# A change to a kernel

A Trainium2 kernel in raw Bass. Each change is traced through the code before it is run; then its result is given, and at the end why.

## The inputs

From the reference program:

~~~python
kernel_name = 'mk_adj_preln_d4_adj_r2_0ea17b'
~~~

The reference program's inputs, by name, type and shape:

~~~text
x: float32 [8, 1024, 128]
adj: float32 [8, 1024, 1024]
nodemask: float32 [8, 1024]
L0_gnn_epsilon: float32 []
L0_gnn_W1: float32 [128, 512]
L0_gnn_b1: float32 [512]
L0_gnn_rms_weight: float32 [512]
L0_gnn_W2: float32 [512, 128]
L0_gnn_b2: float32 [128]
L1_gnn_W_rel: float32 [128, 128]
L1_gnn_b_rel: float32 [128]
L1_gnn_W_root: float32 [128, 128]
L1_gnn_ln_gamma: float32 [128]
L1_gnn_ln_beta: float32 [128]
L2_gnn_weight: float32 [128, 128]
L2_gnn_bias: float32 [128]
L3_gnn_weight: float32 [5, 128, 128]
L3_gnn_w_ih: float32 [384, 128]
L3_gnn_w_hh: float32 [384, 128]
L3_gnn_b_ih: float32 [384]
L3_gnn_b_hh: float32 [384]
~~~

## The kernel

This version passes the check below. Parts that the changes do not touch are left out, as marked.

~~~python
from contextlib import ExitStack
import concourse.bass as bass
from concourse import mybir
ALU = mybir.AluOpType
ACT = mybir.ActivationFunctionType
F32 = mybir.dt.float32
F32R = mybir.dt.float32r
F16 = mybir.dt.float16
BF16 = mybir.dt.bfloat16
F8 = mybir.dt.float8e4
U16 = mybir.dt.uint16
P = 128
EPS_LN = 1e-5
EPS_RMS = 1e-6
HSCALE = 1024.0
AHEAD = {"gru": 0, "front": 1, "next": 2}
HEAD_ADJ = 4
SP_ORDER = [
    "front adj 4, front adj 5, front adj 6, front adj 7, next adj 0, gru mask, gru store 0",
    "gru store 1, next adj 1, next adj 2, next adj 3, next x",
]
PE_ORDER = [
    "gru agg 0 0 0, front adj 4 0, front adj 4 1, gru agg 0 0 1, front adj 5 0, front adj 5 1",
    "gru agg 0 1 0, gru agg 0 1 1, front adj 6 0, front adj 6 1, gru hn 0 0, gru r 0 0",
    "gru z 0 0, gru in 0 0, front adj 7 0, front adj 7 1, gru hn 0 1, gru r 0 1",
    "front turn0 0, gru z 0 1, front turn0 1, front gather 0 0 0, front gather 0 0 1",
    "gru hT 0 0, gru in 0 1, front gather 0 0 2, front gather 0 0 3, front gather 0 1 0",
    "front gather 0 1 1, front gather 0 1 2, front gather 0 1 3, gru agg 1 0 0, gru agg 1 0 1",
    "front mlp1 0, gru hT 0 1, gru hn 1 0, front mlp1 1, gru agg 1 1 0, gru agg 1 1 1",
    "front mlp1 2, gru r 1 0, front mlp1 3, front hidT 0, gru z 1 0, gru in 1 0, gru hn 1 1",
    "front hidT 1, front mlp1 4, gru r 1 1, front mlp1 5, gru z 1 1, front mlp2 0",
    "front hidT 2, gru hT 1 0, gru in 1 1, front hidT 3, front mlp1 6, gru agg 2 0 0",
    "front mlp1 7, gru agg 2 0 1, gru hT 1 1, front mlpT 0, front mlp2 1, front hidT 4",
    "gru agg 2 1 0, front hidT 5, gru agg 2 1 1, front mlpT 1, front mlp2 2, front hidT 6",
    "gru hn 2 0, gru r 2 0, front hidT 7, gru z 2 0, gru in 2 0, front mlpT 2, front mlp2 3",
    "gru hn 2 1, front mlpT 3, gru r 2 1, gru z 2 1, gru hT 2 0, gru in 2 1, gru agg 3 0 0",
    "gru agg 3 0 1, gru hT 2 1, gru hn 3 0, gru agg 3 1 0, gru agg 3 1 1, gru r 3 0",
    "gru z 3 0, gru in 3 0, front turn1 0, front turn1 1, gru hn 3 1, gru r 3 1, gru z 3 1",
    "front gather 1 0 0, front gather 1 0 1, gru hT 3 0, gru in 3 1, front gather 1 0 2",
    "front gather 1 0 3, gru agg 4 0 0, front gather 1 1 0, gru agg 4 0 1, gru hT 3 1",
    "front gather 1 1 1, front gather 1 1 2, gru agg 4 1 0, gru agg 4 1 1, front gather 1 1 3",
    "front conv 1 0, front conv 1 1, front convT 1 0, front convT 1 1, gru hn 4 0, gru r 4 0",
    "gru z 4 0, gru in 4 0, gru hn 4 1, gru r 4 1, gru z 4 1, gru in 4 1, gru hT 4 0",
    "front gather 2 0 0, front gather 2 0 1, front gather 2 0 2, front gather 2 0 3",
    "gru hT 4 1, front gather 2 1 0, front gather 2 1 1, front gather 2 1 2",
    "front gather 2 1 3, front conv 2 0, front conv 2 1, front convT 2 0, front convT 2 1",
    "next adj 0 0, next adj 0 1, next adj 1 0, next adj 1 1, next adj 2 0, next adj 2 1",
    "next adj 3 0, next adj 3 1, front h0T 0, front h0T 1",
]
ACT_ORDER = [
    "front adj 4 0, front adj 4 1, front adj 5 0, front adj 5 1, gru agg 0 0, front adj 6 0",
    "front adj 6 1, gru agg 0 1, gru r 0 0, front input 0, front adj 7 0, front adj 7 1",
    "gru z 0 0, gru 1-z 0 0, gru n 0 0, gru r 0 1, gru hT 0 0, gru z 0 1, gru 1-z 0 1",
    "gru n 0 1, front gather 0 0, front gather 0 1, gru hT 0 1, front square 0",
    "front square 1, gru agg 1 0, front sigmoid 0, front sigmoid 1, gru agg 1 1",
    "front square 2, gru r 1 0, front hidT 0, front square 3, gru z 1 0, gru 1-z 1 0",
    "front hidT 1, front sigmoid 2, gru n 1 0, front square 4, gru r 1 1, front square 5",
    "front sigmoid 3, front hidT 2, gru hT 1 0, front mlp2 0, gru z 1 1, gru 1-z 1 1",
    "front hidT 3, gru n 1 1, front square 6, front sigmoid 4, front square 7, gru hT 1 1",
    "front sigmoid 5, front mlp2 1, front hidT 4, front sigmoid 6, front hidT 5",
    "front sigmoid 7, gru agg 2 0, front hidT 6, gru agg 2 1, front mlp2 2, gru r 2 0",
    "front hidT 7, gru z 2 0, gru 1-z 2 0, gru n 2 0, front mlp2 3, gru r 2 1, gru hT 2 0",
    "gru z 2 1, gru 1-z 2 1, gru n 2 1, gru hT 2 1, front relu1, gru agg 3 0, gru r 3 0",
    "gru agg 3 1, gru z 3 0, front input 1, gru 1-z 3 0, front turn1 0, gru n 3 0",
    "front turn1 1, gru r 3 1, gru hT 3 0, gru z 3 1, gru 1-z 3 1, gru n 3 1, gru hT 3 1",
    "front gather 1 0, gru agg 4 0, front gather 1 1, front conv 1 0, gru agg 4 1",
    "front conv 1 1, gru r 4 0, gru z 4 0, gru 1-z 4 0, gru n 4 0, gru r 4 1, front input 2",
    "gru z 4 1, gru 1-z 4 1, gru n 4 1, front gather 2 0, front gather 2 1, front conv 2 0",
    "front conv 2 1, next adj 0 0, next adj 0 1, next adj 1 0, next adj 1 1, next adj 2 0",
    "next adj 2 1, front h0relu 0, front h0relu 1, next adj 3 0, next adj 3 1, front h0n 0",
    "front h0n 1, front h0T 0, front h0T 1",
]
DVE_ORDER = [
    "front edge 4, front stats 0, front adj 4 0, front adj 4 1, front var 0, front edge 5",
    "front adj 5 0, front adj 5 1, front norm 0, gru agg 0 0, front adj 6 0, front adj 6 1",
    "gru agg 0 1, front edge 6, gru rhn 0 0, front input 0, front adj 7 0, front adj 7 1",
    "gru narg 0 0, front edge 7, front turn0 0, gru zn 0 0, gru h 0 0, gru rhn 0 1",
    "front turn0 1, gru hT 0 0, gru narg 0 1, gru zn 0 1, gru h 0 1, front sum 0",
    "front gather 0 0, front sum 1, front gather 0 1, front mlp1 0, gru hT 0 1, front mlp1 1",
    "front msq 0, front rms 0, gru agg 1 0, front rms 1, front mlp1 2, gru agg 1 1",
    "front mlp1 3, gru rhn 1 0, front hidT 0, front msq 1, gru narg 1 0, front rms 2",
    "front mlp1 4, front hidT 1, front mlp1 5, gru zn 1 0, front rms 3, front msq 2",
    "gru h 1 0, gru rhn 1 1, front hidT 2, gru hT 1 0, gru narg 1 1, front rms 4",
    "front mlp1 6, gru zn 1 1, front hidT 3, gru h 1 1, front mlp1 7, front rms 5",
    "front mlpT 0, front msq 3, gru hT 1 1, front rms 6, front hidT 4, front hidT 5",
    "front rms 7, front mlpT 1, gru agg 2 0, front hidT 6, gru agg 2 1, gru rhn 2 0",
# ... lines 87 to 93 left out
    "gru narg 4 0, front norm 3, gru zn 4 0, gru h 4 0, front input 2, gru rhn 4 1",
    "gru narg 4 1, gru hT 4 0, gru zn 4 1, gru h 4 1, front gather 2 0, gru hT 4 1",
    "front gather 2 1, front convT 2 0, front convT 2 1, next edge 0, front stats 4",
    "next adj 0 0, next adj 0 1, next edge 1, front var 4, next adj 1 0, next adj 1 1",
    "next edge 2, front norm 4, next adj 2 0, next adj 2 1, next edge 3, next adj 3 0",
    "next adj 3 1, front h0n 0, front h0n 1",
]
POOL_ORDER = [
    "front power 0, gru zh 0 0, gru zh 0 1, gru split 1 0, front rms 0, gru split 1 1",
# ... lines 103 to 107 left out
    "front split 0 0, front split 0 1",
]
def adj_preln_kernel(nc, t_in, out):
    x, adj, nodemask = t_in["x"], t_in["adj"], t_in["nodemask"]
    B, N, D = x.shape
    H = t_in["W1"].shape[1]
    L = t_in["WlT"].shape[0]
    KT = N // P
    HB = H // P
    CH = 512
    NC = N // CH
    TC = CH // P
# ... lines 120 to 122 left out
    with ctx:
        def sb(name, shape, dt):
            return ctx.enter_context(nc.sbuf_tensor(name, shape, dt))
        def pb(name):
            return ctx.enter_context(nc.psum_tensor(name, [P, CH], F32))
        per = {}
        def sem(name, per_graph):
            s = ctx.enter_context(nc.semaphore(name))
            per[s.name] = per_graph
            return s
        def nth(signal, g, k):
            value = g * per[signal.name] + k
            return max(value, 0) if isinstance(value, int) else value
        def held(eng, value):
            return value if isinstance(value, int) else eng.to_reg(value)
        adjT_hi = sb("adjT_hi", [P, KT, N], F32R)
        adjT_lo = sb("adjT_lo", [P, KT, N], F32R)
        edges_next = sb("edges_next", [P, KT, N], F8)
        edges = sb("edges", [P, KT, N], F8)
        adj_rows = sb("adj_rows", [P, 2, N], F32)
        xf = sb("xf", [P, KT, D], F32)
        xg = sb("xg", [P, KT, D], F32)
        fn_hi = sb("fn_hi", [P, KT, D], F32R)
        fn_lo = sb("fn_lo", [P, KT, D], F32R)
# ... lines 147 to 163 left out
        NB = H + HB * D + 3 * D + G3
# ... lines 165 to 171 left out
        cols = sb("cols", [P, 16], F32)
        mask = sb("mask", [P, KT], F32)
        stats = sb("stats", [P, KT, 6], F32)
# ... lines 175 to 188 left out
        R_IH, R_L = NB, NB + G3
        O_W1, O_W2, O_REL = 0, H, H + HB * D
        O_ROOT, O_L2 = O_REL + D, O_REL + 2 * D
        O_HH, O_G = O_REL + 3 * D, NB
        def w(o, n=P):
            return w_hi[:, o:o + n], w_lo[:, o:o + n]
        B2, BREL, BL2, BIR, BIZ, BIN, BHR, BHZ, BHN, EPSC, BR, BZ, NEG_BZ = range(13)
        def col(k):
            return cols[:, k:k + 1]
        bank = [pb(f"bank{i}") for i in range(8)]
        P_R, P_Z, P_HN, P_IN = bank[0], bank[1], bank[2], bank[3]
        P_S = bank[4:6]
        P_T = bank[0:2]
        P_F = bank[6:8]
# ... lines 203 to 208 left out
        setup_done = sem("setup_done", 0)
        adj_in = [sem(f"adj_in{i}", 16 * KT // 2) for i in range(2)]
        x_in = sem("x_in", 16)
        mask_in = sem("mask_in", 16)
        out_stored = sem("out_stored", 32)
        adj_turned = sem("adj_turned", 2 * KT)
        adj_hi_done = sem("adj_hi_done", 2 * KT)
        adj_lo_done = sem("adj_lo_done", 2 * KT)
        edges_done = sem("edges_done", KT)
        edges_taken = sem("edges_taken", 1)
        bn_done = sem("bn_done", 5)
# ... lines 220 to 232 left out
        ag_done = sem("ag_done", 6)
# ... lines 234 to 255 left out
        x3_done = sem("x3_done", 2)
# ... lines 257 to 260 left out
        h_new = sem("h_new", 2 * L + 2)
# ... lines 262 to 277 left out
        def run(eng, order, stages, prepare=lambda: None):
            steps = [step.split() for line in order for step in line.split(", ")]
            def go(g, parts):
                for part, name, *k in steps:
                    if part in parts:
                        stages[name](g + AHEAD[part], *map(int, k))
            go(-2, ("next",))
            prepare()
            go(-1, ("front", "next"))
            go(0, ("gru", "front", "next"))
            with eng.Fori(1, B - 2) as g:
                go(g, ("gru", "front", "next"))
            go(B - 2, ("gru", "front"))
            go(B - 1, ("gru",))
        @block.sync
        def _(sp):
            def load_x(f):
                count = held(sp, nth(x3_done, f, 0))
                sp.wait_ge(setup_done, 1)
                sp.wait_ge(x3_done, count)
                sp.dma_start(xf[:, :, :], x[f, :, :].rearrange("(t p) d -> p t d", p=P)
                             ).then_inc(x_in, 16)
            def load_adj(f, t):
                count = held(sp, nth(adj_turned, f, 2 * t - 2))
                sp.wait_ge(setup_done, 1)
                sp.wait_ge(adj_turned, count)
                count = held(sp, nth(edges_done, f, t - 1))
                sp.wait_ge(setup_done, 1)
                sp.wait_ge(edges_done, count)
                sp.dma_start(adj_rows[:, t % 2, :], adj[f, t * P:(t + 1) * P, :]
                             ).then_inc(adj_in[t % 2], 16)
            def load_mask(g):
                count = held(sp, nth(out_done, g, 0))
                sp.wait_ge(setup_done, 1)
                sp.wait_ge(out_done, count)
                sp.dma_start(mask[:, :], nodemask[g, :, :]).then_inc(mask_in, 16)
            def store(g, c):
                count = held(sp, nth(out_done, g, c + 1))
                sp.wait_ge(setup_done, 1)
                sp.wait_ge(out_done, count)
                sp.dma_start(out[g, c * CH:(c + 1) * CH, :].rearrange("(t p) d -> p t d", p=P),
                             xg[:, c * TC:(c + 1) * TC, :]).then_inc(out_stored, 16)
            run(sp, SP_ORDER, {"x": load_x, "adj": load_adj, "mask": load_mask, "store": store})
            sp.wait_ge(out_stored, nth(out_stored, B, 0))
        N_WLOADS = 16 * 18
        @block.tensor
        def _(pe):
            def product(ps, weight, moving, start, stop):
                (wh, wl), (mh, ml) = weight, moving
                pe.matmul(ps, wh, mh, start=start, stop=False)
                pe.matmul(ps, wl, mh, start=False, stop=False)
                return pe.matmul(ps, wh, ml, start=False, stop=stop)
            def turn(ps, tiles):
                for j, tile in enumerate(tiles):
                    last = pe.transpose(ps[:, j * P:(j + 1) * P], tile, ident[:, :])
                return last
            def adj_turn(f, t, q):
                pe.wait_ge(adj_in[t % 2], nth(adj_in[t % 2], f, 16 * (t // 2 + 1)))
                if t == 0:
                    pe.wait_ge(x3_done, nth(x3_done, f, q + 1 - 2))
                if t == HEAD_ADJ:
                    pe.wait_ge(h_new, nth(h_new, f, q + 1 - 12))
                pe.wait_ge(adj_lo_done, nth(adj_lo_done, f, 2 * t + q - 1))
                turn(P_F[q], [adj_rows[:, t % 2, (4 * q + j) * P:(4 * q + j + 1) * P]
                              for j in range(4)]).then_inc(adj_turned, 1)
            def h_turn0(f, c):
                pe.wait_ge(normed, nth(normed, f, 1))
                pe.wait_ge(adj_lo_done, nth(adj_lo_done, f, 2 * (KT - 1) + c + 1))
                turn(P_F[c], [c1[:, c * TC + j, :] for j in range(TC)]).then_inc(fn_turned, 1)
            def gather(f, layer, c, quarter):
                pe.wait_ge(fn_lo_done, nth(fn_lo_done, f, layer + 1))
                if layer == 0:
                    pe.wait_ge(adj_lo_done, nth(adj_lo_done, f, 2 * KT))
                    pe.wait_ge(ehT_done, nth(ehT_done, f, c + 1))
                if layer == 1:
                    pe.wait_ge(hT_lo_done, nth(hT_lo_done, f, c + 1))
                if layer == 2:
                    pe.wait_ge(x2_done, nth(x2_done, f, c + 1))
                cs = slice(c * CH, (c + 1) * CH)
                for m in range(quarter * KT // 4, (quarter + 1) * KT // 4):
                    last = product(P_F[c][:, :], (fn_hi[:, m, :], fn_lo[:, m, :]),
                                   (adjT_hi[:, m, cs], adjT_lo[:, m, cs]),
                                   start=(m == 0), stop=(m == KT - 1))
                if quarter == 3:
                    last.then_inc(ag_done, 1)
            def mlp1(f, t):
                if t == 0:
                    pe.wait_ge(w_lo_done, 1)
# ... lines 366 to 372 left out
            def hid_turn(f, t):
                pe.wait_ge(x1_done, nth(x1_done, f, t // 2 - 1))
                pe.wait_ge(silu_done, nth(silu_done, f, t + 1))
                pe.wait_ge(hidT_lo_done, nth(hidT_lo_done, f, t))
                turn(P_F[1], [hid[:, t % 4, b * P:(b + 1) * P] for b in range(HB)]
                     ).then_inc(hid_turned, 1)
# ... lines 379 to 388 left out
            def mlp_turn(f, v):
                pe.wait_ge(mlp_biased, nth(mlp_biased, f, v + 1))
                pe.wait_ge(hidT_lo_done, nth(hidT_lo_done, f, min(2 * v + 4, KT)))
                pe.wait_ge(x1_done, nth(x1_done, f, v))
                turn(P_F[1], [mlp_outT[:, j * P:(j + 1) * P] for j in range(2)]).then_inc(mlp_turned, 1)
            def h_turn1(f, c):
                pe.wait_ge(affine, nth(affine, f, 1))
                pe.wait_ge(x1_done, nth(x1_done, f, 4))
                turn(P_F[c], [c2[:, c * TC + j, :] for j in range(TC)]).then_inc(fn_turned, 1)
            def conv(f, layer, c):
                cs = slice(c * CH, (c + 1) * CH)
                pe.wait_ge(ag_lo_done, nth(ag_lo_done, f, 2 * layer + 1 + c))
# ... lines 401 to 407 left out
            def conv_turn(f, layer, c):
                pe.wait_ge(conv_biased, nth(conv_biased, f, 2 * layer - 2 + c + 1))
                turn(P_F[c], [conv_outT[:, (c * TC + j) * P:(c * TC + j + 1) * P]
                              for j in range(TC)]).then_inc(conv_turned, 1)
            def h0_turn(f, c):
                pe.wait_ge(hr_done, nth(hr_done, f, c + 1))
                if isinstance(f, int) and f == B - 1:
                    pe.wait_ge(x3_done, nth(x3_done, f, c + 1))
                else:
                    pe.wait_ge(adj_lo_done, nth(adj_lo_done, f + 1, 2 * HEAD_ADJ - 1 + c))
                turn(P_F[c], [c1[:, c * TC + j, :] for j in range(TC)]).then_inc(h0_turned, 1)
            def gru_gather(g, s, half, c):
                if s == 0 and half == 0 and c == 0:
                    count = held(pe, nth(edges_taken, g, 1))
                    pe.wait_ge(setup_done, 1)
                    pe.wait_ge(edges_taken, count)
                count = held(pe, nth(gn_lo_done, g, 2 * s + half + 1))
                pe.wait_ge(setup_done, 1)
                pe.wait_ge(gn_lo_done, count)
                for m in range(half * TC, (half + 1) * TC):
                    for part in (gn_hi, gn_lo):
                        last = pe.matmul(P_S[c][:, :], part[:, m, :],
                                         edges[:, m, c * CH:(c + 1) * CH],
                                         start=(m == 0 and part is gn_hi),
                                         stop=(m == KT - 1 and part is gn_lo))
                if half == 1:
                    last.then_inc(s_done, 1)
            def state(c):
                cs = slice(c * CH, (c + 1) * CH)
                return h_hi[:, cs], h_lo[:, cs]
            def arrived(c):
                cs = slice(c * CH, (c + 1) * CH)
                return s_hi[:, cs], s_lo[:, cs]
            def gate_hn(g, s, c):
                i = 2 * s + c
                pe.wait_ge(h_lo_done, nth(h_lo_done, g, i + 1))
                pe.wait_ge(rhn_done, nth(rhn_done, g, i))
                product(P_HN[:, :], w(O_HH + 2 * D), state(c), True, True).then_inc(gate_done, 1)
# ... lines 446 to 454 left out
            def gate_z(g, s, c):
                i = 2 * s + c
                pe.wait_ge(keep_done, nth(keep_done, g, i))
                product(P_Z[:, :], w(O_HH + D), state(c), True, False)
                product(P_Z[:, :], w(O_G + s * G3 + D), arrived(c), False, True
                        ).then_inc(gate_done, 1)
            def gate_in(g, s, c):
                i = 2 * s + c
                pe.wait_ge(narg_done, nth(narg_done, g, i))
                product(P_IN[:, :], w(O_G + s * G3 + 2 * D), arrived(c), True, True
                        ).then_inc(gate_done, 1)
            def state_turn(g, s, c):
                pe.wait_ge(h_new, nth(h_new, g, 2 + 2 * s + c + 1))
                if c == 0:
                    pe.wait_ge(rz_done, nth(rz_done, g, 4 * s + 3))
                else:
                    pe.wait_ge(keep_done, nth(keep_done, g, 2 * s + 2))
                turn(P_T[c], [h[:, (c * TC + j) * P:(c * TC + j + 1) * P] for j in range(TC)]
                     ).then_inc(h_turned, 1)
            def fold_weights():
                pe.wait_ge(w_loaded, N_WLOADS)
                for l in range(L):
                    pe.matmul(bank[l][:, 0:G3], raw[:, R_L + l * D:R_L + (l + 1) * D],
                              raw[:, R_IH:R_IH + G3], start=True, stop=True).then_inc(fold_done, 1)
            pe.wait_ge(ident_done, 3)
            run(pe, PE_ORDER, {
                "adj": adj_turn, "turn0": h_turn0, "gather": gather, "mlp1": mlp1,
                "hidT": hid_turn, "mlp2": mlp2, "mlpT": mlp_turn, "turn1": h_turn1, "conv": conv,
                "convT": conv_turn, "h0T": h0_turn, "agg": gru_gather, "hn": gate_hn, "r": gate_r,
                "in": gate_in, "z": gate_z, "hT": state_turn}, fold_weights)
        @block.scalar
        def _(act):
            def load_w(dst, src):
                act.dma_start(dst, src).then_inc(w_loaded, 16)
# ... lines 489 to 502 left out
                load_w(col(k), t_in[name].rearrange("(p a) -> p a", a=1))
            load_w(cols[:, BIR:BIR + 3], t_in["b_ih"])
            load_w(cols[:, BHR:BHR + 3], t_in["b_hh"])
            def adj_hi(f, t, q):
                act.wait_ge(adj_turned, nth(adj_turned, f, 2 * t + q + 1))
                act.activation(adjT_hi[:, 4 * q:4 * q + 4, t * P:(t + 1) * P],
                               P_F[q][:, :].rearrange("p (j n) -> p j n", j=4), ACT.Copy
                               ).then_inc(adj_hi_done, 1)
            def input_hi(f, layer):
                if layer == 1:
                    act.wait_ge(affine, nth(affine, f, 1))
                    act.activation(fn_hi[:, :, :], c2, ACT.Copy).then_inc(fn_hi_done, 1)
                else:
                    act.wait_ge(normed, nth(normed, f, 1 if layer == 0 else 4))
                    act.activation(fn_hi[:, :, :], c1, ACT.Relu).then_inc(fn_hi_done, 1)
            def agg_hi(f, layer, c):
                cs = slice(c * CH, (c + 1) * CH)
                if layer == 0:
                    act.wait_ge(ag_summed, nth(ag_summed, f, c + 1))
                    act.activation(ag_hi[:, cs], ehT[:, cs], ACT.Copy).then_inc(ag_hi_done, 1)
                else:
                    act.wait_ge(ag_done, nth(ag_done, f, 2 * layer + c + 1))
                    act.activation(ag_hi[:, cs], P_F[c][:, :], ACT.Copy).then_inc(ag_hi_done, 1)
            def square(f, t):
                act.wait_ge(hid_biased, nth(hid_biased, f, t + 1))
                act.wait_ge(squared, nth(squared, f, t))
                act.activation(junk[:, :], hid[:, t % 4, :], ACT.Square,
                               accum_out=ssq[:, t:t + 1]).then_inc(squared, 1)
            def sigmoid(f, t):
                act.wait_ge(hid_normed, nth(hid_normed, f, t + 1))
                act.wait_ge(silu_done, nth(silu_done, f, t - 1))
                act.activation(sig[:, t % 2, :], hid[:, t % 4, :], ACT.Sigmoid).then_inc(sig_done, 1)
            def hidT_hi(f, t):
                act.wait_ge(hid_turned, nth(hid_turned, f, t + 1))
                act.activation(
                    y_hi[:, :].rearrange("p (b n) -> p b n", b=HB)[:, :, (t % 2) * P:(t % 2 + 1) * P],
                    P_F[1][:, :].rearrange("p (b n) -> p b n", b=HB), ACT.Copy
                ).then_inc(hidT_hi_done, 1)
            def mlp_bias(f, v):
                act.wait_ge(mlp_done, nth(mlp_done, f, v + 1))
                act.wait_ge(mlp_turned, nth(mlp_turned, f, v))
                act.activation(mlp_outT[:, :], P_F[0][:, 0:2 * P], ACT.Identity, bias=col(B2)
                               ).then_inc(mlp_biased, 1)
            def relu1(f):
                act.wait_ge(normed, nth(normed, f, 2))
                act.activation(c1, c1, ACT.Relu).then_inc(relud, 1)
            def hT_hi(f, c):
                cs = slice(c * CH, (c + 1) * CH)
                act.wait_ge(fn_turned, nth(fn_turned, f, 2 + c + 1))
                act.activation(y_hi[:, cs], P_F[c][:, :], ACT.Copy).then_inc(hT_hi_done, 1)
# ... lines 553 to 559 left out
            def h0_relu(f, c):
                part = c1[:, c * TC:(c + 1) * TC, :]
                act.wait_ge(normed, nth(normed, f, 5))
                act.activation(part, part, ACT.Relu, scale=HSCALE).then_inc(hr_done, 1)
            def h0_nodes_hi(f, c):
                ts = slice(c * TC, (c + 1) * TC)
                act.wait_ge(hr_done, nth(hr_done, f, c + 1))
                act.wait_ge(s_done, nth(s_done, f, 0))
                act.activation(gn_hi[:, ts, :], c1[:, ts, :], ACT.Copy).then_inc(gn_hi_done, 1)
            def h0(f, c):
                cs = slice(c * CH, (c + 1) * CH)
                act.wait_ge(h0_turned, nth(h0_turned, f, c + 1))
                act.wait_ge(h_turned, nth(h_turned, f, 0))
                act.activation(h[:, cs], P_F[c][:, :], ACT.Copy, scale=1.0 / HSCALE
                               ).then_inc(h_new, 1)
            def arrived_hi(g, s, c):
                act.wait_ge(s_done, nth(s_done, g, 2 * s + c + 1))
                act.activation(s_hi[:, c * CH:(c + 1) * CH], P_S[c][:, :], ACT.Copy,
                               scale=1.0 / HSCALE).then_inc(s_hi_done, 1)
            def sig_r(g, s, c):
                act.wait_ge(gate_done, nth(gate_done, g, 4 * (2 * s + c) + 2))
                act.activation(r_t[:, c, :], P_R[:, :], ACT.Sigmoid, bias=col(BR)).then_inc(rz_done, 1)
            def sig_z(g, s, c):
                act.wait_ge(gate_done, nth(gate_done, g, 4 * (2 * s + c) + 3))
                act.activation(z_t[:, c, :], P_Z[:, :], ACT.Sigmoid, bias=col(BZ)).then_inc(rz_done, 1)
            def one_minus_z(g, s, c):
                i = 2 * s + c
                act.wait_ge(gate_done, nth(gate_done, g, 4 * i + 3))
                act.wait_ge(rhn_done, nth(rhn_done, g, i + 1))
                act.activation(r_t[:, c, :], P_Z[:, :], ACT.Sigmoid, bias=col(NEG_BZ), scale=-1.0
                               ).then_inc(keep_done, 1)
            def tanh_n(g, s, c):
                act.wait_ge(narg_done, nth(narg_done, g, 2 * s + c + 1))
                act.activation(n_t[:, c, :], n_t[:, c, :], ACT.Tanh, bias=col(BIN)).then_inc(n_done, 1)
            def nodes_hi(g, s, c):
                act.wait_ge(h_turned, nth(h_turned, g, 2 * s + c + 1))
                act.activation(gn_hi[:, c * TC:(c + 1) * TC, :],
                               P_T[c][:, :].rearrange("p (t d) -> p t d", d=D), ACT.Copy,
                               scale=HSCALE).then_inc(gn_hi_done, 1)
# ... lines 599 to 612 left out
        def _(dve):
            def norm_in(j):
                return (xf, xf, c1, xf, xg)[j]
# ... lines 616 to 659 left out
            def input_lo(f, layer):
# ... lines 661 to 665 left out
                else:
                    dve.wait_ge(normed, nth(normed, f, 1 if layer == 0 else 4))
                    dve.scalar_tensor_tensor(fn_lo[:, :, :], c1, 0.0, fn_hi[:, :, :].bitcast(F32),
                                             ALU.max, ALU.subtract).then_inc(fn_lo_done, 1)
            def edge(f, t):
                count = held(dve, nth(adj_in[t % 2], f, 16 * (t // 2 + 1)))
                dve.wait_ge(setup_done, 1)
                dve.wait_ge(adj_in[t % 2], count)
                count = held(dve, nth(edges_taken, f, 0))
                dve.wait_ge(setup_done, 1)
                dve.wait_ge(edges_taken, count)
                dve.tensor_scalar(edges_next[:, t, :], adj_rows[:, t % 2, :], 0.0, None, ALU.not_equal,
                                  saturate=False).then_inc(edges_done, 1)
            def adj_lo(f, t, q):
                js, ns = slice(4 * q, 4 * q + 4), slice(t * P, (t + 1) * P)
                dve.wait_ge(adj_hi_done, nth(adj_hi_done, f, 2 * t + q + 1))
                dve.tensor_tensor(adjT_lo[:, js, ns],
                                  P_F[q][:, :].rearrange("p (j n) -> p j n", j=4),
                                  adjT_hi[:, js, ns].bitcast(F32), ALU.subtract
                                  ).then_inc(adj_lo_done, 1)
            def eps_h(f, c):
                dve.wait_ge(fn_turned, nth(fn_turned, f, c + 1))
                dve.tensor_scalar(ehT[:, c * CH:(c + 1) * CH], P_F[c][:, :], 0.0, col(EPSC),
                                  ALU.max, ALU.mult).then_inc(ehT_done, 1)
            def agg_sum(f, c):
                cs = slice(c * CH, (c + 1) * CH)
                dve.wait_ge(ag_done, nth(ag_done, f, c + 1))
                dve.tensor_tensor(ehT[:, cs], P_F[c][:, :], ehT[:, cs], ALU.add
                                  ).then_inc(ag_summed, 1)
            def agg_lo(f, layer, c):
                cs = slice(c * CH, (c + 1) * CH)
                src = ehT[:, cs] if layer == 0 else P_F[c][:, :]
                dve.wait_ge(ag_hi_done, nth(ag_hi_done, f, 2 * layer + c + 1))
                dve.tensor_tensor(ag_lo[:, cs], src, ag_hi[:, cs].bitcast(F32), ALU.subtract
                                  ).then_inc(ag_lo_done, 1)
            def mlp1_bias(f, t):
                dve.wait_ge(hid_done, nth(hid_done, f, t + 1))
                dve.wait_ge(hid_turned, nth(hid_turned, f, t - 3))
                dve.tensor_tensor(hid[:, t % 4, :], P_F[0][:, :], b1_b[:, :], ALU.add
                                  ).then_inc(hid_biased, 1)
            def mean_square(f, v):
                dve.wait_ge(squared, nth(squared, f, 2 * v + 2))
                dve.tensor_scalar(mseps[:, 2 * v:2 * v + 2], ssq[:, 2 * v:2 * v + 2], 1.0 / H,
                                  EPS_RMS, ALU.mult, ALU.add).then_inc(mseps_done, 1)
            def rms_norm(f, t):
                dve.wait_ge(rrms_done, nth(rrms_done, f, t // 2 + 1))
                dve.scalar_tensor_tensor(hid[:, t % 4, :], hid[:, t % 4, :], rrms[:, t:t + 1],
                                         rms_b[:, :], ALU.mult, ALU.mult).then_inc(hid_normed, 1)
# ... lines 714 to 721 left out
            def x1(f, v):
                part = xf[:, 2 * v:2 * v + 2, :]
                dve.wait_ge(mlp_turned, nth(mlp_turned, f, v + 1))
                dve.tensor_tensor(part, P_F[1][:, 0:2 * P].rearrange("p (t d) -> p t d", d=D),
                                  part, ALU.add).then_inc(x1_done, 1)
            def hT_lo(f, c):
                cs = slice(c * CH, (c + 1) * CH)
                dve.wait_ge(hT_hi_done, nth(hT_hi_done, f, c + 1))
                dve.tensor_tensor(y_lo[:, cs], P_F[c][:, :], y_hi[:, cs].bitcast(F32), ALU.subtract
                                  ).then_inc(hT_lo_done, 1)
# ... lines 732 to 743 left out
            def take_edges(f):
                dve.wait_ge(s_done, nth(s_done, f, 0))
                dve.wait_ge(edges_done, nth(edges_done, f, KT))
                dve.tensor_copy(edges[:, :, :].bitcast(U16), edges_next[:, :, :].bitcast(U16)
                                ).then_inc(edges_taken, 1)
            def h0_nodes_lo(f, c):
                ts = slice(c * TC, (c + 1) * TC)
                dve.wait_ge(gn_hi_done, nth(gn_hi_done, f, c + 1))
                dve.tensor_tensor(gn_lo[:, ts, :], c1[:, ts, :], gn_hi[:, ts, :], ALU.subtract
                                  ).then_inc(gn_lo_done, 1)
# ... lines 754 to 765 left out
            def n_arg(g, s, c):
                i = 2 * s + c
                dve.wait_ge(gate_done, nth(gate_done, g, 4 * i + 4))
                dve.wait_ge(rhn_done, nth(rhn_done, g, i + 1))
                dve.tensor_tensor(n_t[:, c, :], P_IN[:, :], n_t[:, c, :], ALU.add).then_inc(narg_done, 1)
# ... lines 771 to 832 left out
            def add_skip(f):
                pool.wait_ge(relud, nth(relud, f, 1))
                pool.tensor_tensor(xf[:, :, :], xf[:, :, :], c1, ALU.add).then_inc(skip_added, 1)
            def rms_power(f, v):
                pool.wait_ge(mseps_done, nth(mseps_done, f, v + 1))
                pool.tensor_tensor(rrms[:, 2 * v:2 * v + 2], mseps[:, 2 * v:2 * v + 2],
                                   neghalf[:, 0:2], ALU.pow).then_inc(rrms_done, 1)
            def silu(f, t):
                pool.wait_ge(sig_done, nth(sig_done, f, t + 1))
                pool.tensor_tensor(hid[:, t % 4, :], hid[:, t % 4, :], sig[:, t % 2, :],
                                   ALU.mult).then_inc(silu_done, 1)
            def old_part(g, s, c):
                cs = slice(c * CH, (c + 1) * CH)
                pool.wait_ge(rz_done, nth(rz_done, g, 2 * (2 * s + c) + 2))
                pool.tensor_tensor(z_t[:, c, :], z_t[:, c, :], h[:, cs], ALU.mult
                                   ).then_inc(old_part_done, 1)
# ... lines 849 to 865 left out
def kernel(**inputs):
# ... lines 867 to 869 left out
    from concourse.bass_utils import run_bass_kernel_spmd as _run
    c = _np.ascontiguousarray
    laid = {
        "x": c(inputs["x"]), "adj": c(inputs["adj"]), "nodemask": c(_np.transpose(inputs["nodemask"].reshape(8, 8, 128), (0, 2, 1))),
        "epsilon": c(inputs["L0_gnn_epsilon"]).reshape(1),
        "W1": c(inputs["L0_gnn_W1"]), "b1": c(inputs["L0_gnn_b1"]), "rms": c(inputs["L0_gnn_rms_weight"]),
        "W2": c(inputs["L0_gnn_W2"]), "b2": c(inputs["L0_gnn_b2"]),
# ... lines 877 to 882 left out
        "b_ih": c(_np.transpose(inputs["L3_gnn_b_ih"].reshape(3, 128))),
        "b_hh": c(_np.transpose(inputs["L3_gnn_b_hh"].reshape(3, 128))),
    }
    nc = _bacc.Bacc("TRN2", target_bir_lowering=False, num_devices=1)
    arrays, args = {}, {}
    for name, a in laid.items():
        arrays[f"in_{name}_dram"] = a
        args[name] = nc.dram_tensor(f"in_{name}_dram", a.shape, _mybir.dt.from_np(a.dtype),
                                    kind="ExternalInput").ap()
    out = nc.dram_tensor("out_0_dram", laid["x"].shape, _mybir.dt.from_np(laid["x"].dtype),
# ... lines 893 to 897 left out
~~~

## The check

Each version is built for the chip and then run in the instruction-level simulator with its race detector on. The run must end, and the outputs must be finite and agree with the reference within bounds. A version can fail by a data race, a semaphore race, a deadlock, NaN or inf, wrong values, a read of memory that it has not written, or a refusal by the build. The simulator fills memory that was never written with NaN and refuses most reads of bytes that still belong to an earlier tile.

## Change 1, to the kernel above

~~~diff
--- before.py
+++ after.py
@@ -15,49 +15,48 @@
 HSCALE = 1024.0
 AHEAD = {"gru": 0, "front": 1, "next": 2}
 HEAD_ADJ = 4
+COLS = 4
 SP_ORDER = [
-    "front adj 4, front adj 5, front adj 6, front adj 7, next adj 0, gru mask, gru store 0",
-    "gru store 1, next adj 1, next adj 2, next adj 3, next x",
+    "front cols 4, front adj 4, front cols 5, front adj 5, front cols 6, front adj 6",
+    "front cols 7, front adj 7, next cols 0, next adj 0, gru mask, gru store 0, gru store 1",
+    "next cols 1, next adj 1, next cols 2, next adj 2, next cols 3, next adj 3, next x",
 ]
 PE_ORDER = [
-    "gru agg 0 0 0, front adj 4 0, front adj 4 1, gru agg 0 0 1, front adj 5 0, front adj 5 1",
-    "gru agg 0 1 0, gru agg 0 1 1, front adj 6 0, front adj 6 1, gru hn 0 0, gru r 0 0",
-    "gru z 0 0, gru in 0 0, front adj 7 0, front adj 7 1, gru hn 0 1, gru r 0 1",
-    "front turn0 0, gru z 0 1, front turn0 1, front gather 0 0 0, front gather 0 0 1",
-    "gru hT 0 0, gru in 0 1, front gather 0 0 2, front gather 0 0 3, front gather 0 1 0",
-    "front gather 0 1 1, front gather 0 1 2, front gather 0 1 3, gru agg 1 0 0, gru agg 1 0 1",
-    "front mlp1 0, gru hT 0 1, gru hn 1 0, front mlp1 1, gru agg 1 1 0, gru agg 1 1 1",
-    "front mlp1 2, gru r 1 0, front mlp1 3, front hidT 0, gru z 1 0, gru in 1 0, gru hn 1 1",
-    "front hidT 1, front mlp1 4, gru r 1 1, front mlp1 5, gru z 1 1, front mlp2 0",
-    "front hidT 2, gru hT 1 0, gru in 1 1, front hidT 3, front mlp1 6, gru agg 2 0 0",
-    "front mlp1 7, gru agg 2 0 1, gru hT 1 1, front mlpT 0, front mlp2 1, front hidT 4",
-    "gru agg 2 1 0, front hidT 5, gru agg 2 1 1, front mlpT 1, front mlp2 2, front hidT 6",
-    "gru hn 2 0, gru r 2 0, front hidT 7, gru z 2 0, gru in 2 0, front mlpT 2, front mlp2 3",
-    "gru hn 2 1, front mlpT 3, gru r 2 1, gru z 2 1, gru hT 2 0, gru in 2 1, gru agg 3 0 0",
-    "gru agg 3 0 1, gru hT 2 1, gru hn 3 0, gru agg 3 1 0, gru agg 3 1 1, gru r 3 0",
-    "gru z 3 0, gru in 3 0, front turn1 0, front turn1 1, gru hn 3 1, gru r 3 1, gru z 3 1",
-    "front gather 1 0 0, front gather 1 0 1, gru hT 3 0, gru in 3 1, front gather 1 0 2",
-    "front gather 1 0 3, gru agg 4 0 0, front gather 1 1 0, gru agg 4 0 1, gru hT 3 1",
-    "front gather 1 1 1, front gather 1 1 2, gru agg 4 1 0, gru agg 4 1 1, front gather 1 1 3",
-    "front conv 1 0, front conv 1 1, front convT 1 0, front convT 1 1, gru hn 4 0, gru r 4 0",
-    "gru z 4 0, gru in 4 0, gru hn 4 1, gru r 4 1, gru z 4 1, gru in 4 1, gru hT 4 0",
-    "front gather 2 0 0, front gather 2 0 1, front gather 2 0 2, front gather 2 0 3",
-    "gru hT 4 1, front gather 2 1 0, front gather 2 1 1, front gather 2 1 2",
-    "front gather 2 1 3, front conv 2 0, front conv 2 1, front convT 2 0, front convT 2 1",
-    "next adj 0 0, next adj 0 1, next adj 1 0, next adj 1 1, next adj 2 0, next adj 2 1",
-    "next adj 3 0, next adj 3 1, front h0T 0, front h0T 1",
+    "gru agg 0 0 0, gru agg 0 0 1, gru agg 0 1 0, gru agg 0 1 1, gru hn 0 0, gru r 0 0",
+    "gru z 0 0, gru in 0 0, gru hn 0 1, gru r 0 1, front turn0 0, gru z 0 1, front turn0 1",
+    "front gather 0 0 0, front gather 0 0 1, gru hT 0 0, gru in 0 1, front gather 0 0 2",
+    "front gather 0 0 3, front gather 0 1 0, front gather 0 1 1, front gather 0 1 2",
+    "front gather 0 1 3, gru agg 1 0 0, gru agg 1 0 1, front mlp1 0, gru hT 0 1, gru hn 1 0",
+    "front mlp1 1, gru agg 1 1 0, gru agg 1 1 1, front mlp1 2, gru r 1 0, front mlp1 3",
+    "front hidT 0, gru z 1 0, gru in 1 0, gru hn 1 1, front hidT 1, front mlp1 4, gru r 1 1",
+    "front mlp1 5, gru z 1 1, front mlp2 0, front hidT 2, gru hT 1 0, gru in 1 1",
+    "front hidT 3, front mlp1 6, gru agg 2 0 0, front mlp1 7, gru agg 2 0 1, gru hT 1 1",
+    "front mlpT 0, front mlp2 1, front hidT 4, gru agg 2 1 0, front hidT 5, gru agg 2 1 1",
+    "front mlpT 1, front mlp2 2, front hidT 6, gru hn 2 0, gru r 2 0, front hidT 7, gru z 2 0",
+    "gru in 2 0, front mlpT 2, front mlp2 3, gru hn 2 1, front mlpT 3, gru r 2 1, gru z 2 1",
+    "gru hT 2 0, gru in 2 1, gru agg 3 0 0, gru agg 3 0 1, gru hT 2 1, gru hn 3 0",
+    "gru agg 3 1 0, gru agg 3 1 1, gru r 3 0, gru z 3 0, gru in 3 0, front turn1 0",
+    "front turn1 1, gru hn 3 1, gru r 3 1, gru z 3 1, front gather 1 0 0, front gather 1 0 1",
+    "gru hT 3 0, gru in 3 1, front gather 1 0 2, front gather 1 0 3, gru agg 4 0 0",
+    "front gather 1 1 0, gru agg 4 0 1, gru hT 3 1, front gather 1 1 1, front gather 1 1 2",
+    "gru agg 4 1 0, gru agg 4 1 1, front gather 1 1 3, front conv 1 0, front conv 1 1",
+    "front convT 1 0, front convT 1 1, gru hn 4 0, gru r 4 0, gru z 4 0, gru in 4 0",
+    "gru hn 4 1, gru r 4 1, gru z 4 1, gru in 4 1, gru hT 4 0, front gather 2 0 0",
+    "front gather 2 0 1, front gather 2 0 2, front gather 2 0 3, gru hT 4 1",
+    "front gather 2 1 0, front gather 2 1 1, front gather 2 1 2, front gather 2 1 3",
+    "front conv 2 0, front conv 2 1, front convT 2 0, front convT 2 1, front h0T 0",
+    "front h0T 1",
 ]
 ACT_ORDER = [
-    "front adj 4 0, front adj 4 1, front adj 5 0, front adj 5 1, gru agg 0 0, front adj 6 0",
-    "front adj 6 1, gru agg 0 1, gru r 0 0, front input 0, front adj 7 0, front adj 7 1",
-    "gru z 0 0, gru 1-z 0 0, gru n 0 0, gru r 0 1, gru hT 0 0, gru z 0 1, gru 1-z 0 1",
-    "gru n 0 1, front gather 0 0, front gather 0 1, gru hT 0 1, front square 0",
-    "front square 1, gru agg 1 0, front sigmoid 0, front sigmoid 1, gru agg 1 1",
-    "front square 2, gru r 1 0, front hidT 0, front square 3, gru z 1 0, gru 1-z 1 0",
-    "front hidT 1, front sigmoid 2, gru n 1 0, front square 4, gru r 1 1, front square 5",
-    "front sigmoid 3, front hidT 2, gru hT 1 0, front mlp2 0, gru z 1 1, gru 1-z 1 1",
-    "front hidT 3, gru n 1 1, front square 6, front sigmoid 4, front square 7, gru hT 1 1",
-    "front sigmoid 5, front mlp2 1, front hidT 4, front sigmoid 6, front hidT 5",
+    "front adj 4, front adj 5, gru agg 0 0, front adj 6, gru agg 0 1, gru r 0 0",
+    "front input 0, front adj 7, gru z 0 0, gru 1-z 0 0, gru n 0 0, gru r 0 1, gru hT 0 0",
+    "gru z 0 1, gru 1-z 0 1, gru n 0 1, front gather 0 0, front gather 0 1, gru hT 0 1",
+    "front square 0, front square 1, gru agg 1 0, front sigmoid 0, front sigmoid 1",
+    "gru agg 1 1, front square 2, gru r 1 0, front hidT 0, front square 3, gru z 1 0",
+    "gru 1-z 1 0, front hidT 1, front sigmoid 2, gru n 1 0, front square 4, gru r 1 1",
+    "front square 5, front sigmoid 3, front hidT 2, gru hT 1 0, front mlp2 0, gru z 1 1",
+    "gru 1-z 1 1, front hidT 3, gru n 1 1, front square 6, front sigmoid 4, front square 7",
+    "gru hT 1 1, front sigmoid 5, front mlp2 1, front hidT 4, front sigmoid 6, front hidT 5",
     "front sigmoid 7, gru agg 2 0, front hidT 6, gru agg 2 1, front mlp2 2, gru r 2 0",
     "front hidT 7, gru z 2 0, gru 1-z 2 0, gru n 2 0, front mlp2 3, gru r 2 1, gru hT 2 0",
     "gru z 2 1, gru 1-z 2 1, gru n 2 1, gru hT 2 1, front relu1, gru agg 3 0, gru r 3 0",
@@ -66,21 +65,19 @@
     "front gather 1 0, gru agg 4 0, front gather 1 1, front conv 1 0, gru agg 4 1",
     "front conv 1 1, gru r 4 0, gru z 4 0, gru 1-z 4 0, gru n 4 0, gru r 4 1, front input 2",
     "gru z 4 1, gru 1-z 4 1, gru n 4 1, front gather 2 0, front gather 2 1, front conv 2 0",
-    "front conv 2 1, next adj 0 0, next adj 0 1, next adj 1 0, next adj 1 1, next adj 2 0",
-    "next adj 2 1, front h0relu 0, front h0relu 1, next adj 3 0, next adj 3 1, front h0n 0",
-    "front h0n 1, front h0T 0, front h0T 1",
+    "front conv 2 1, next adj 0, next adj 1, next adj 2, front h0relu 0, front h0relu 1",
+    "next adj 3, front h0n 0, front h0n 1, front h0T 0, front h0T 1",
 ]
 DVE_ORDER = [
-    "front edge 4, front stats 0, front adj 4 0, front adj 4 1, front var 0, front edge 5",
-    "front adj 5 0, front adj 5 1, front norm 0, gru agg 0 0, front adj 6 0, front adj 6 1",
-    "gru agg 0 1, front edge 6, gru rhn 0 0, front input 0, front adj 7 0, front adj 7 1",
-    "gru narg 0 0, front edge 7, front turn0 0, gru zn 0 0, gru h 0 0, gru rhn 0 1",
-    "front turn0 1, gru hT 0 0, gru narg 0 1, gru zn 0 1, gru h 0 1, front sum 0",
-    "front gather 0 0, front sum 1, front gather 0 1, front mlp1 0, gru hT 0 1, front mlp1 1",
-    "front msq 0, front rms 0, gru agg 1 0, front rms 1, front mlp1 2, gru agg 1 1",
-    "front mlp1 3, gru rhn 1 0, front hidT 0, front msq 1, gru narg 1 0, front rms 2",
-    "front mlp1 4, front hidT 1, front mlp1 5, gru zn 1 0, front rms 3, front msq 2",
-    "gru h 1 0, gru rhn 1 1, front hidT 2, gru hT 1 0, gru narg 1 1, front rms 4",
+    "front edge 4, front stats 0, front adj 4, front var 0, front edge 5, front adj 5",
+    "front norm 0, gru agg 0 0, front adj 6, gru agg 0 1, front edge 6, gru rhn 0 0",
+    "front input 0, front adj 7, gru narg 0 0, front edge 7, front turn0 0, gru zn 0 0",
+    "gru h 0 0, gru rhn 0 1, front turn0 1, gru hT 0 0, gru narg 0 1, gru zn 0 1, gru h 0 1",
+    "front sum 0, front gather 0 0, front sum 1, front gather 0 1, front mlp1 0, gru hT 0 1",
+    "front mlp1 1, front msq 0, front rms 0, gru agg 1 0, front rms 1, front mlp1 2",
+    "gru agg 1 1, front mlp1 3, gru rhn 1 0, front hidT 0, front msq 1, gru narg 1 0",
+    "front rms 2, front mlp1 4, front hidT 1, front mlp1 5, gru zn 1 0, front rms 3",
+    "front msq 2, gru h 1 0, gru rhn 1 1, front hidT 2, gru hT 1 0, gru narg 1 1, front rms 4",
     "front mlp1 6, gru zn 1 1, front hidT 3, gru h 1 1, front mlp1 7, front rms 5",
     "front mlpT 0, front msq 3, gru hT 1 1, front rms 6, front hidT 4, front hidT 5",
     "front rms 7, front mlpT 1, gru agg 2 0, front hidT 6, gru agg 2 1, gru rhn 2 0",
@@ -94,9 +91,8 @@
     "gru narg 4 0, front norm 3, gru zn 4 0, gru h 4 0, front input 2, gru rhn 4 1",
     "gru narg 4 1, gru hT 4 0, gru zn 4 1, gru h 4 1, front gather 2 0, gru hT 4 1",
     "front gather 2 1, front convT 2 0, front convT 2 1, next edge 0, front stats 4",
-    "next adj 0 0, next adj 0 1, next edge 1, front var 4, next adj 1 0, next adj 1 1",
-    "next edge 2, front norm 4, next adj 2 0, next adj 2 1, next edge 3, next adj 3 0",
-    "next adj 3 1, front h0n 0, front h0n 1",
+    "next adj 0, next edge 1, front var 4, next adj 1, next edge 2, front norm 4, next adj 2",
+    "next edge 3, next adj 3, front h0n 0, front h0n 1",
 ]
 POOL_ORDER = [
     "front power 0, gru zh 0 0, gru zh 0 1, gru split 1 0, front rms 0, gru split 1 1",
@@ -108,7 +104,7 @@
     "front split 0 0, front split 0 1",
 ]
 def adj_preln_kernel(nc, t_in, out):
-    x, adj, nodemask = t_in["x"], t_in["adj"], t_in["nodemask"]
+    x, adj, adjT, nodemask = t_in["x"], t_in["adj"], t_in["adjT"], t_in["nodemask"]
     B, N, D = x.shape
     H = t_in["W1"].shape[1]
     L = t_in["WlT"].shape[0]
@@ -140,6 +136,7 @@
         edges_next = sb("edges_next", [P, KT, N], F8)
         edges = sb("edges", [P, KT, N], F8)
         adj_rows = sb("adj_rows", [P, 2, N], F32)
+        adj_cols = sb("adj_cols", [P, COLS, N], F32)
         xf = sb("xf", [P, KT, D], F32)
         xg = sb("xg", [P, KT, D], F32)
         fn_hi = sb("fn_hi", [P, KT, D], F32R)
@@ -211,9 +208,9 @@
         x_in = sem("x_in", 16)
         mask_in = sem("mask_in", 16)
         out_stored = sem("out_stored", 32)
-        adj_turned = sem("adj_turned", 2 * KT)
-        adj_hi_done = sem("adj_hi_done", 2 * KT)
-        adj_lo_done = sem("adj_lo_done", 2 * KT)
+        cols_in = [sem(f"cols_in{i}", 16 * KT // COLS) for i in range(COLS)]
+        adj_hi_done = sem("adj_hi_done", KT)
+        adj_lo_done = sem("adj_lo_done", KT)
         edges_done = sem("edges_done", KT)
         edges_taken = sem("edges_taken", 1)
         bn_done = sem("bn_done", 5)
@@ -298,14 +295,17 @@
                 sp.dma_start(xf[:, :, :], x[f, :, :].rearrange("(t p) d -> p t d", p=P)
                              ).then_inc(x_in, 16)
             def load_adj(f, t):
-                count = held(sp, nth(adj_turned, f, 2 * t - 2))
-                sp.wait_ge(setup_done, 1)
-                sp.wait_ge(adj_turned, count)
                 count = held(sp, nth(edges_done, f, t - 1))
                 sp.wait_ge(setup_done, 1)
                 sp.wait_ge(edges_done, count)
                 sp.dma_start(adj_rows[:, t % 2, :], adj[f, t * P:(t + 1) * P, :]
                              ).then_inc(adj_in[t % 2], 16)
+            def load_cols(f, m):
+                count = held(sp, nth(adj_lo_done, f, m - COLS + 1))
+                sp.wait_ge(setup_done, 1)
+                sp.wait_ge(adj_lo_done, count)
+                sp.dma_start(adj_cols[:, m % COLS, :], adjT[f, m * P:(m + 1) * P, :]
+                             ).then_inc(cols_in[m % COLS], 16)
             def load_mask(g):
                 count = held(sp, nth(out_done, g, 0))
                 sp.wait_ge(setup_done, 1)
@@ -317,7 +317,7 @@
                 sp.wait_ge(out_done, count)
                 sp.dma_start(out[g, c * CH:(c + 1) * CH, :].rearrange("(t p) d -> p t d", p=P),
                              xg[:, c * TC:(c + 1) * TC, :]).then_inc(out_stored, 16)
-            run(sp, SP_ORDER, {"x": load_x, "adj": load_adj, "mask": load_mask, "store": store})
+            run(sp, SP_ORDER, {"x": load_x, "adj": load_adj, "cols": load_cols, "mask": load_mask, "store": store})
             sp.wait_ge(out_stored, nth(out_stored, B, 0))
         N_WLOADS = 16 * 18
         @block.tensor
@@ -331,23 +331,15 @@
                 for j, tile in enumerate(tiles):
                     last = pe.transpose(ps[:, j * P:(j + 1) * P], tile, ident[:, :])
                 return last
-            def adj_turn(f, t, q):
-                pe.wait_ge(adj_in[t % 2], nth(adj_in[t % 2], f, 16 * (t // 2 + 1)))
-                if t == 0:
-                    pe.wait_ge(x3_done, nth(x3_done, f, q + 1 - 2))
-                if t == HEAD_ADJ:
-                    pe.wait_ge(h_new, nth(h_new, f, q + 1 - 12))
-                pe.wait_ge(adj_lo_done, nth(adj_lo_done, f, 2 * t + q - 1))
-                turn(P_F[q], [adj_rows[:, t % 2, (4 * q + j) * P:(4 * q + j + 1) * P]
-                              for j in range(4)]).then_inc(adj_turned, 1)
             def h_turn0(f, c):
                 pe.wait_ge(normed, nth(normed, f, 1))
-                pe.wait_ge(adj_lo_done, nth(adj_lo_done, f, 2 * (KT - 1) + c + 1))
+                pe.wait_ge(x3_done, nth(x3_done, f, 0))
+                pe.wait_ge(h_new, nth(h_new, f, c + 1 - 12))
                 turn(P_F[c], [c1[:, c * TC + j, :] for j in range(TC)]).then_inc(fn_turned, 1)
             def gather(f, layer, c, quarter):
                 pe.wait_ge(fn_lo_done, nth(fn_lo_done, f, layer + 1))
                 if layer == 0:
-                    pe.wait_ge(adj_lo_done, nth(adj_lo_done, f, 2 * KT))
+                    pe.wait_ge(adj_lo_done, nth(adj_lo_done, f, 2 * quarter + 2))
                     pe.wait_ge(ehT_done, nth(ehT_done, f, c + 1))
                 if layer == 1:
                     pe.wait_ge(hT_lo_done, nth(hT_lo_done, f, c + 1))
@@ -411,10 +403,7 @@
                               for j in range(TC)]).then_inc(conv_turned, 1)
             def h0_turn(f, c):
                 pe.wait_ge(hr_done, nth(hr_done, f, c + 1))
-                if isinstance(f, int) and f == B - 1:
-                    pe.wait_ge(x3_done, nth(x3_done, f, c + 1))
-                else:
-                    pe.wait_ge(adj_lo_done, nth(adj_lo_done, f + 1, 2 * HEAD_ADJ - 1 + c))
+                pe.wait_ge(x3_done, nth(x3_done, f, c + 1))
                 turn(P_F[c], [c1[:, c * TC + j, :] for j in range(TC)]).then_inc(h0_turned, 1)
             def gru_gather(g, s, half, c):
                 if s == 0 and half == 0 and c == 0:
@@ -478,7 +467,7 @@
                               raw[:, R_IH:R_IH + G3], start=True, stop=True).then_inc(fold_done, 1)
             pe.wait_ge(ident_done, 3)
             run(pe, PE_ORDER, {
-                "adj": adj_turn, "turn0": h_turn0, "gather": gather, "mlp1": mlp1,
+                "turn0": h_turn0, "gather": gather, "mlp1": mlp1,
                 "hidT": hid_turn, "mlp2": mlp2, "mlpT": mlp_turn, "turn1": h_turn1, "conv": conv,
                 "convT": conv_turn, "h0T": h0_turn, "agg": gru_gather, "hn": gate_hn, "r": gate_r,
                 "in": gate_in, "z": gate_z, "hT": state_turn}, fold_weights)
@@ -503,10 +492,10 @@
                 load_w(col(k), t_in[name].rearrange("(p a) -> p a", a=1))
             load_w(cols[:, BIR:BIR + 3], t_in["b_ih"])
             load_w(cols[:, BHR:BHR + 3], t_in["b_hh"])
-            def adj_hi(f, t, q):
-                act.wait_ge(adj_turned, nth(adj_turned, f, 2 * t + q + 1))
-                act.activation(adjT_hi[:, 4 * q:4 * q + 4, t * P:(t + 1) * P],
-                               P_F[q][:, :].rearrange("p (j n) -> p j n", j=4), ACT.Copy
+            def adj_hi(f, m):
+                act.wait_ge(cols_in[m % COLS], nth(cols_in[m % COLS], f, 16 * (m // COLS + 1)))
+                act.wait_ge(ag_done, nth(ag_done, f, 0))
+                act.activation(adjT_hi[:, m, :], adj_cols[:, m % COLS, :], ACT.Copy
                                ).then_inc(adj_hi_done, 1)
             def input_hi(f, layer):
                 if layer == 1:
@@ -676,12 +665,10 @@
                 dve.wait_ge(edges_taken, count)
                 dve.tensor_scalar(edges_next[:, t, :], adj_rows[:, t % 2, :], 0.0, None, ALU.not_equal,
                                   saturate=False).then_inc(edges_done, 1)
-            def adj_lo(f, t, q):
-                js, ns = slice(4 * q, 4 * q + 4), slice(t * P, (t + 1) * P)
-                dve.wait_ge(adj_hi_done, nth(adj_hi_done, f, 2 * t + q + 1))
-                dve.tensor_tensor(adjT_lo[:, js, ns],
-                                  P_F[q][:, :].rearrange("p (j n) -> p j n", j=4),
-                                  adjT_hi[:, js, ns].bitcast(F32), ALU.subtract
+            def adj_lo(f, m):
+                dve.wait_ge(adj_hi_done, nth(adj_hi_done, f, m + 1))
+                dve.tensor_tensor(adjT_lo[:, m, :], adj_cols[:, m % COLS, :],
+                                  adjT_hi[:, m, :].bitcast(F32), ALU.subtract
                                   ).then_inc(adj_lo_done, 1)
             def eps_h(f, c):
                 dve.wait_ge(fn_turned, nth(fn_turned, f, c + 1))
@@ -870,7 +857,7 @@
     from concourse.bass_utils import run_bass_kernel_spmd as _run
     c = _np.ascontiguousarray
     laid = {
-        "x": c(inputs["x"]), "adj": c(inputs["adj"]), "nodemask": c(_np.transpose(inputs["nodemask"].reshape(8, 8, 128), (0, 2, 1))),
+        "x": c(inputs["x"]), "adj": c(inputs["adj"]), "adjT": c(_np.transpose(inputs["adj"], (0, 2, 1))), "nodemask": c(_np.transpose(inputs["nodemask"].reshape(8, 8, 128), (0, 2, 1))),
         "epsilon": c(inputs["L0_gnn_epsilon"]).reshape(1),
         "W1": c(inputs["L0_gnn_W1"]), "b1": c(inputs["L0_gnn_b1"]), "rms": c(inputs["L0_gnn_rms_weight"]),
         "W2": c(inputs["L0_gnn_W2"]), "b2": c(inputs["L0_gnn_b2"]),
@@ -883,7 +870,7 @@
         "b_ih": c(_np.transpose(inputs["L3_gnn_b_ih"].reshape(3, 128))),
         "b_hh": c(_np.transpose(inputs["L3_gnn_b_hh"].reshape(3, 128))),
     }
-    nc = _bacc.Bacc("TRN2", target_bir_lowering=False, num_devices=1)
+    nc = _bacc.Bacc("TRN2", target_bir_lowering=False, num_devices=1, dynamic_dma_scratch_size=1024)
     arrays, args = {}, {}
     for name, a in laid.items():
         arrays[f"in_{name}_dram"] = a
~~~

### Trace

1. The diff, hunk by hunk:
   - Orders: PE loses every `adj` step. ACT and DVE `adj` go from (t, q) to m. SP gains `cols`. `COLS = 4` is new.
   - Inputs and buffers: `adjT` is added, and `adj_cols` [P, 4, N] F32 (16 KiB per partition).
   - Semaphores: `adj_turned` goes. `cols_in[0..3]` arrive at 32 per graph. `adj_hi_done` and `adj_lo_done` drop from 16 to 8 per graph.
   - SP: `load_adj` loses its `adj_turned` wait; `load_cols` is new.
   - PE: `adj_turn` goes; waits change in `h_turn0`, `gather` and `h0_turn`.
   - ACT/DVE: `adj_hi` and `adj_lo` read `adj_cols` instead of banks 6 and 7.
   - Host: transposed `adjT`; `dynamic_dma_scratch_size=1024`.

2. Is the layout the same? The old code turned the tile of rows t, columns J, and put it at `adjT_hi[:, J, t*P:(t+1)*P]`, so element [p, J, n] = adj[n, J*128+p]. The new DMA gives `adj_cols[p, m%4, n]` = adjT[m*128+p, n] = adj[n, m*128+p]. With J = m they are identical. `_np.transpose(..., (0, 2, 1))` provides exactly this array.

3. `adj_rows` slots. Load t overwrites the slot of t-2. `nth(edges_done, f, t - 1)` is 8f+t-1, reached when edge t-2 has finished. For f=0, t=0 and 1 the value is 0. For t=7 it is 8f+6, edge 5. For f=1, t=0 it is 7, edge 6 of graph 0. With `adj_turn` gone, `edge` on DVE is the only printed reader, so that wait covers the slot.

4. `adj_cols` slots. Load m needs `adj_lo` of m-4 finished: 8f+m-3. At f=0, m=0..3 the value clamps to 0; m=4 gives 1; m=7 gives 4. At f=1, m=0 gives 5, `adj_lo(0,4)`. The ACT reader is covered too, since `adj_lo` waits `adj_hi_done` 8f+m+1. DVE reads the DMA data behind ACT's `cols_in` wait by the same chain.

5. `cols_in`. Slot 0 takes m=0 and m=4: waits at 32f+16 and 32f+32. Could two DMAs in flight fill one count? The Trainium skill's page on DMA warns of that for a shared semaphore. Load 4 is not issued before `adj_lo(f,0)`, which follows ACT's wait for the first 16. One DMA per semaphore is in flight. `adj_in` behaves likewise, with load t+2 behind edge t.

6. May ACT overwrite `adjT_hi` while PE gathers graph f-1? `ag_done` is 6 per graph (3 layers, 2 chunks), incremented by the last matmul of quarter 3. `nth(ag_done, f, 0)` = 6f covers all gathers of f-1. The TensorE page states matmuls complete in program order, so earlier quarters are done. `adj_lo` inherits this through `adj_hi_done`.

7. `gather`, layer 0. Quarter 0 reads m=0,1 and waits 8f+2; quarter 3 reads m=6,7 and waits 8f+8. Each equals the needed `adj_lo` count. Layers 1 and 2 follow these waits on PE.

8. Banks 6 and 7 in `h_turn0(f,c)`. The last writer is `h0_turn(f-1,c)`, read by ACT `h0(f-1,c)`, which raises `h_new`. With 12 per graph, `nth(h_new, f, c + 1 - 12)` = 12(f-1)+c+1, exactly that increment. f=0 clamps to 0; f=1, c=1 gives 2. The next use is `gather`, behind `ehT_done`, so `eps_h` has read the bank.

9. `h0_turn(f,c)` now overwrites right after `conv_turn(2,c)`. It waits `x3_done` 2f+c+1, the count which the old code used both in its last-graph branch and for `adj_turn(0)` writing that bank. The body of `conv_add` is left out. The printed `hr_done` wait also follows `normed` 5, computed from `xg` after the third layer's output.

10. Waits that vanished with `adj_turn`: did another buffer lean on them? `norm 0` writes `c1` on DVE, while PE `h0_turn(f-1)` reads `c1`. Formerly DVE `adj 4` implied PE had passed h0T. Now DVE `adj 4` and `adj 5` wait ACT's `adj_hi_done`; on ACT those come after `h0(f-1, 0..1)`, which waited `h0_turned`. ACT is strict FIFO by the skill, so the read precedes the norm.
    - `fn_hi`: `input_hi(f,0)` overwrites what gather 2 of f-1 read. ACT's own `ag_done` ≥ 6f wait stands before it.
    - Bank 1 is both `P_Z` and `P_T[1]`. Gate z 0 0 follows hT 4 1 of the previous graph, read by DVE. PE's `gn_lo_done` wait is met by `h0n`, which follows `gru hT 4 1` in DVE's order. `gate_r` is partly left out, but PE has already passed the same `gn_lo_done` wait.

11. Deadlock in a middle trip, f=g+1. SP: cols 4 waits adj_lo 0, done the previous trip; adj 4 waits edge 2; cols 5, adj 5 wait adj 1, edge 3; cols 6 waits adj 2; adj 6 waits edge 4, first on DVE; cols 7 waits adj 3; adj 7 waits edge 5, before norm 0. Next cols 0 waits adj 4; next adj 0 waits edge 6.
    - DVE has adj 6 before edge 6: it needs cols 6, issued before load adj 6. DVE adj 7 precedes edge 7, and cols 7 precedes adj 7 on SP. No circle.
    - ACT: adj 7 follows input 0, which needs norm 0 on DVE, earlier than DVE adj 7. Next cols 1 stands behind the stores, as the DVE/ACT next adj 1 stand behind the GRU's end.
    - PE: turn0 0 needs norm 0 and the earlier h0; gather 0 0 0 needs DVE turn0 0, preceded by narg 0 0, whose `gru in 0 0` is earlier on PE.

12. First and last trips. go(-2): SP loads cols/adj 0..3 and x of graph 0; ACT waits `ag_done` 0; PE has no `next` step and goes to `fold_weights`, on banks 0 to 4. go(-1): next f=1 waits `ag_done` 6, reached by gather 2 1 3 ahead of it. go(B-2) has no `next`, and `h0_turn(B-1)` no longer needs a branch. Step counts per semaphore match: 8 `adj` steps per graph.

13. Legality and space. ACT Copy from F32 SBUF to F32R and DVE subtract in SBUF are ordinary operands. `adj_cols` adds 16384 bytes; if the builder's scratch shrinks from the 16 KiB the skill states to 1024, 15360 return, net 1024. The full total cannot be formed because allocations are left out. The scratch serves GpSimd DMA descriptors; no printed load is issued there, though part of the Pool code is left out.

14. Weighing. No printed line yields a race, a miscount or a circle. The riskiest new access is the early PE write in `h_turn0` to banks 6 and 7, closed by `nth(h_new, f, c + 1 - 12)`; next is ACT's overwrite of `adjT_hi`, closed by `nth(ag_done, f, 0)`. What remains is space and unseen waits. The forecast is a pass.

Verdict before the run: it passes the check (chance of passing: 85 in 100).

### Result

The version passed the check.

## Why change 1 passed

A near version failed with a semaphore race:

~~~text
SemaphoreRace: Activation (I-4417) waits for semaphore $112 cols_in >= 16, which can be met by SP (I-54) (incremented it to 16) and also by SP (I-66) (incremented it to 48): on hardware the wait may pass after either.
~~~

From that version to this one:

~~~diff
--- before.py
+++ after.py
@@ -16,5 +16,5 @@
 AHEAD = {"gru": 0, "front": 1, "next": 2}
 HEAD_ADJ = 4
-COLS = 3
+COLS = 4
 SP_ORDER = [
     "front cols 4, front adj 4, front cols 5, front adj 5, front cols 6, front adj 6",
@@ -209,5 +209,5 @@
         mask_in = sem("mask_in", 16)
         out_stored = sem("out_stored", 32)
-        cols_in = sem("cols_in", 16 * KT)
+        cols_in = [sem(f"cols_in{i}", 16 * KT // COLS) for i in range(COLS)]
         adj_hi_done = sem("adj_hi_done", KT)
         adj_lo_done = sem("adj_lo_done", KT)
@@ -306,5 +306,5 @@
                 sp.wait_ge(adj_lo_done, count)
                 sp.dma_start(adj_cols[:, m % COLS, :], adjT[f, m * P:(m + 1) * P, :]
-                             ).then_inc(cols_in, 16)
+                             ).then_inc(cols_in[m % COLS], 16)
             def load_mask(g):
                 count = held(sp, nth(out_done, g, 0))
@@ -494,5 +494,5 @@
             load_w(cols[:, BHR:BHR + 3], t_in["b_hh"])
             def adj_hi(f, m):
-                act.wait_ge(cols_in, nth(cols_in, f, 16 * (m + 1)))
+                act.wait_ge(cols_in[m % COLS], nth(cols_in[m % COLS], f, 16 * (m // COLS + 1)))
                 act.wait_ge(ag_done, nth(ag_done, f, 0))
                 act.activation(adjT_hi[:, m, :], adj_cols[:, m % COLS, :], ACT.Copy
~~~

The place most easily broken is the completion count of the new `adj_cols` loads. `load_cols` waits only for `adj_lo_done` of `m - COLS`, so up to `COLS` column loads are outstanding together. In this version each slot has its own semaphore: the increment is `.then_inc(cols_in[m % COLS], 16)` and the reader waits on `cols_in[m % COLS]` for `16 * (m // COLS + 1)`. A slot's next load is issued only after `adj_lo` of its previous tile, which follows ACT's wait, so one load per semaphore is in flight.

The near version had a single `cols_in`, three slots, and the wait `nth(cols_in, f, 16 * (m + 1))`. For f=0, m=0 that is 16. Loads 0, 1 and 2 clear their slot wait at 0 and can all be in flight; together they bring 48. The message says just this: `cols_in >= 16` can be met by the increment to 16 or by the one to 48. That the two are loads 0 and 2 is likely, since only ids are given.

The deciding rule comes from the message and from the skill's DMA page: loads in flight that share a semaphore can fill each other's count, so one semaphore per in-flight slot is needed where a wait counts only some of them.

On a chip. No chip run of this version is shown, and a pass in the simulator leaves that open.

The trace in hindsight. The forecast was right. Step 5 decided it: it asked whether two DMAs in flight could fill one `cols_in` count and closed that with load 4 standing behind `adj_lo(f,0)`.

Step 11 holds where it says "cols 4 waits adj_lo 0, done the previous trip; adj 4 waits edge 2". `nth(adj_lo_done, f, m - COLS + 1)` at m=4 is 8f+1, which is `adj_lo` 0, so that part holds; `nth(edges_done, f, t - 1)` at t=4 is 8f+3, edge 2, and also holds.

Step 9 rested on the left-out `conv_add`, step 10 partly on `gate_r` and the norm stages, and step 13 on unseen allocations. The pass settles the space doubt and, for the simulator, the ordering doubts.

To carry over. When a change adds DMA loads into rotating slots, count how many can be in flight under the slot-reuse wait, and check that no two of them increment the same semaphore where a wait counts one and not the other.
